# A change to a kernel

A Trainium2 kernel in raw Bass. Each change is traced through the code before it is run; then its result is given, and at the end why.

## The inputs

The reference program's inputs, by name, type and shape:

~~~text
x: float32 [3125, 64]
src: int32 [103125]
dst: int32 [103125]
edge_attr_3: float32 [103125, 3]
L0_gnn_W: float32 [64, 64]
L0_gnn_c: float32 [1]
L1_gnn_W: float32 [64]
L1_gnn_a: float32 [128]
L2_gnn_Wd1: float32 [3, 64]
L2_gnn_bd1: float32 [64]
L2_gnn_g1: float32 [64]
L2_gnn_b1: float32 [64]
L2_gnn_Wd2: float32 [64, 64]
L2_gnn_bd2: float32 [64]
L2_gnn_g2: float32 [64]
L2_gnn_b2: float32 [64]
L2_gnn_W1: float32 [64, 64]
L2_gnn_W2: float32 [64, 64]
L2_gnn_W3: float32 [64, 64]
L3_gnn_W1_l: float32 [64, 128]
L3_gnn_W1_r: float32 [64, 128]
L3_gnn_b1: float32 [128]
L3_gnn_W3_l: float32 [128, 64]
L3_gnn_W3_r: float32 [128, 64]
L3_gnn_b3: float32 [64]
~~~

## The kernel

This version passes the check below. Parts that the changes do not touch are left out, as marked.

~~~python
from contextlib import ExitStack
import concourse.bass as bass
import numpy as np
from concourse import mybir
P = 128
N = 3125
E = 103125
F = 64
NBK = -(-N // P)
NP = NBK * P
PADN = NP - 1
CT = 4
NCH = -(-E // (2 * CT * P))
NT = 2 * CT * NCH
HT = NT // 2
EP = NT * P
NG = -(-NT // P)
BANK = 512
SPANS = [(k * BANK, min(BANK, NP - k * BANK)) for k in range(-(-NP // BANK))]
# ... lines 20 to 23 left out
AX = mybir.AxisListType
# ... lines 25 to 27 left out
I32 = mybir.dt.int32
def tools(nc, ctx):
# ... lines 30 to 34 left out
    def sb(name, shape, dt=F32):
        return ctx.enter_context(nc.sbuf_tensor(name, shape, dt))
    def ps(name, shape):
        return ctx.enter_context(nc.psum_tensor(name, shape, F32))
    def sem(name, pool_dma=False):
        if pool_dma:
            return nc.alloc_semaphore(name)
        used.append(ctx.enter_context(nc.semaphore(name)))
        return used[-1]
# ... lines 44 to 53 left out
    steps = {}
# ... lines 55 to 63 left out
        then = Count(dve, step)
        V, TS = nc.vector, nc.vector.tensor_scalar
# ... lines 66 to 88 left out
NPW = P // WIN
# ... lines 90 to 95 left out
HI = NITEM // 2
def edge_tables(nc, d, k):
    with ExitStack() as ctx:
        sb, ps, sem = tools(nc, ctx)
# ... lines 100 to 107 left out
        ends = sb("end_rows", [P, 2, P])
# ... lines 109 to 127 left out
        prod = sb("wd1_prod", [F, 10])
        gram = sb("wd1_gram", [P, 10])
        tps = ctx.enter_context(nc.psum_tensor("tps", [P, 2, 4, BANK], F32))
        loaded = sem("ends_loaded")
        dl_loaded = sem("dst_loaded")
        stored = sem("starts_stored")
        ready_f = sem("ends_float")
        turned = sem("ends_turned")
# ... lines 136 to 144 left out
        prods = sem("wd1_prods")
# ... lines 146 to 157 left out
        with nc.Block() as block:
# ... lines 159 to 175 left out
                nc.tensor.matmul(tps[:, 0, 0, 0:2], k["upper"][0:WPART, :], rng[0:WPART, 2:4], start=True, stop=True)
                nc.tensor.matmul(tps[:, 0, 0, 2:3], k["ones"][0:WPART, :], rng[0:WPART, 2:3], start=True,
                                 stop=True).then_inc(started, 1)
# ... lines 179 to 200 left out
                nc.tensor.matmul(tps[:, 1, 1, 0:10], k["ones"][0:F, :], prod[:, :], start=True,
                                 stop=True).then_inc(gram_ready, 1)
            @block.scalar
            def _(act):
                nc.scalar.preload_act_table_set("natural_log_exp_and_others")
                act.wait_ge(formed, 1)
                nc.scalar.activation(form[:, 0, :], form[:, 0, :], ACT.Ln, bias=k["eps"][:, 0:1]).then_inc(lned, 1)
                act.wait_ge(lned, 1)
                nc.scalar.activation(form[:, 3, :], form[:, 0, :], ACT.Exp, scale=-0.5).then_inc(rooted, 1)
            @block.vector
            def _(dve):
# ... lines 212 to 214 left out
                then(V.tensor_copy(ends[:, 0, :], k["ident"][:, 0:1].to_broadcast([P, P])))
                then(V.tensor_copy(ends[:, 1, :], k["ident"][:, P - 1:P].to_broadcast([P, P])))
# ... lines 217 to 263 left out
                both = [tps[:, j, 2:4, 0:HI] for j in range(2)]
# ... lines 265 to 351 left out
def constants(nc, k):
    with ExitStack() as ctx:
        _, _, sem = tools(nc, ctx)
# ... lines 355 to 360 left out
        with nc.Block() as block:
            @block.gpsimd
            def _(pool):
                G = nc.gpsimd
                G.iota(ioi[:, :], pattern=[[1, NP]], base=-SHIFT, channel_multiplier=0).then_inc(io_made, 1)
                G.iota(iop[:, :], pattern=[[1, P]], base=0, channel_multiplier=0).then_inc(io_made, 1)
                G.iota(iob[:, :], pattern=[[1, NITEM]], base=0, channel_multiplier=0).then_inc(io_made, 1)
                G.iota(iot[:, :], pattern=[[P, NG]], base=0, channel_multiplier=1).then_inc(io_made, 1)
                G.iota(iow[:, :], pattern=[[WIN, 2], [WIN * WPART, 2]], base=0, channel_multiplier=WIN).then_inc(io_made, 1)
# ... lines 370 to 374 left out
                def where(name, op, fill, base, pattern, mult):
                    return G.affine_select(out=k[name][:, :], in_=k[name][:, :], compare_op=op, fill=fill, base=base,
                                           pattern=pattern, channel_multiplier=mult)
# ... lines 378 to 380 left out
                where("half_sel", ALU.is_ge, 0.0, 0, [[1, P]], -F).then_inc(made, 1)
# ... lines 382 to 384 left out
            def _(dve):
                dve.wait_ge(io_made, 5)
                nc.vector.tensor_copy(k["iota16"][:, :], ioi[:, :])
                nc.vector.tensor_copy(k["iota_blk"][:, :], iop[:, :])
                nc.vector.tensor_copy(k["iota_item"][:, :], iob[:, :])
                nc.vector.tensor_copy(k["tile_no"][:, :], iot[:, :])
                nc.vector.tensor_copy(k["win_first"][:, :], iow[:, :])
EPS = 1e-15
CLIP = 0.98
LN_EPS = 1e-5
# ... lines 395 to 401 left out
        self.eng, self.sem, self.n, self.at = eng, sem, 0, {}
    def __call__(self, ins, name=None):
        self.mark(ins, name)
        self.eng.wait_ge(self.sem, self.n)
    def mark(self, ins, name=None):
        self.n += 1
        ins.then_inc(self.sem, 1)
        if name:
            self.at[name] = self.n
def over_blocks(eng, body):
    with eng.Fori(0, NBK // 2) as h:
        body(h, 0)
# ... lines 414 to 420 stand in the diff
                                   k["ident"][:, :])
    last.then_inc(last_sem, 1)
def back_blocks(pe, nc, k, psum, cols, width, last_sem):
    for b in range(NBK):
        last = nc.tensor.transpose(psum[:, b // 7, (b % 7) * width:(b % 7 + 1) * width],
                                   cols[0:width, b * P:(b + 1) * P], k["ident"][0:width, 0:width])
    last.then_inc(last_sem, 1)
def norm_sq(nc, then, out, v, sq, name=None):
    then(nc.vector.tensor_tensor(sq[:, :, :], v, v, ALU.mult))
    then(nc.vector.tensor_reduce(out, sq[:, :, :], AX.X, ALU.add), name)
def limit_norm(nc, then, v, nrm, t, lim, c2=None):
# ... lines 432 to 445 left out
    then(nc.vector.scalar_tensor_tensor(out=out, in0=out, scalar=0.5, in1=small, op0=ALU.mult, op1=ALU.subtract))
# ... lines 447 to 449 left out
def layernorm_stats(nc, then, v, sq, m, var, name):
    then(nc.vector.tensor_reduce(m, v, AX.X, ALU.add))
    then(nc.vector.tensor_scalar(m, m, 1 / F, None, ALU.mult))
    then(nc.vector.tensor_tensor(v, v, spread(m), ALU.subtract))
    then(nc.vector.tensor_tensor(sq[:, :, :], v, v, ALU.mult))
    then(nc.vector.tensor_reduce(var, sq[:, :, :], AX.X, ALU.add))
    then(nc.vector.tensor_scalar(var, var, 1 / F, LN_EPS, ALU.mult, ALU.add), name)
def hyperbolic_nodes(nc, d, k):
    with ExitStack() as ctx:
        sb, ps, sem = tools(nc, ctx)
# ... lines 460 to 465 left out
        col = sb("n_col", [P, 14, NBK])
        ss, nr, t1, t2, th, pn, at, small, lnp, lnm, y, nu, by, lim = (col[:, i, :] for i in range(14))
        pt = ps("n_pt", [P, 7, BANK])
        loaded, dsem, asem = sem("l0_loaded"), sem("l0_dve"), sem("l0_act")
        turned, evac, prod, aug_turned, aug_evac = (sem(f"l0_{x}") for x in
# ... lines 471 to 473 left out
        NS = len(SPANS)
        with nc.Block() as block:
            @block.sync
            def _(sp):
                sp.dma_start(c1, d["c"].unsqueeze(0).to_broadcast([P, 1])).then_inc(loaded, 16)
                sp.dma_start(x[:, :, :], d["x"].rearrange("(b p) f -> p b f", p=P)).then_inc(loaded, 16)
                sp.dma_start(W[:, :], d["W0"]).then_inc(loaded, 16)
            steps = {}
# ... lines 482 to 559 left out
            def _(act):
                at_ = steps["dve"]
# ... lines 562 to 589 left out
            def _(pe):
                at_ = steps["dve"]
                def turn(i, nodes, width, turned_):
                    for b in range(4 * i, min(NBK, 4 * i + 4)):
                        last = nc.tensor.transpose(pt[0:width, i, (b % 4) * P:(b % 4 + 1) * P], nodes[:, b, 0:width],
                                                   k["ident"][:, :])
                    last.then_inc(turned_, 1)
# ... lines 597 to 616 left out
def pair_distances(nc, d, k):
    with ExitStack() as ctx:
        sb, ps, sem = tools(nc, ctx)
# ... lines 620 to 637 left out
        lhs_ready, loaded, stored, fixed, penned, leasted = (
            [sem(f"pd_{x}{s}") for s in range(2)]
            for x in ("lhs_ready", "loaded", "stored", "fixed", "penned", "leasted"))
        prods, clipped, raised, lowered, topped = (
            sem(f"pd_{x}") for x in ("prods", "clipped", "raised", "lowered", "topped"))
        top_far, top_turned, top_taken, top_near, top_rooted, diag, row, row_out = (
            sem(f"pd_{x}") for x in ("top_far", "top_turned", "top_taken", "top_near", "top_rooted", "diag", "row",
                                     "row_out"))
        NS = len(SPANS)
# ... lines 647 to 669 left out
            def _(pool):
                def left(h, s):
                    pool.wait_ge(prods, 2 * NS * h)
                    nc.gpsimd.tensor_copy(lhs[:, s, :], k["hT"][0:W66, 1, bass.ds((2 * h + s) * P, P)])\
                      .then_inc(lhs_ready[s], 1)
                over_blocks(pool, left)
# ... lines 676 to 703 left out
                    nc.tensor.matmul(dn[:, b % 2, 0:P], k["ones"][:, :], dg[:, b % 2, :],
                                     start=True, stop=True).then_inc(row, 1)
# ... lines 706 to 780 left out
                V.tensor_scalar(off[:, :], k["ident"][:, :], -1.0, 1.0, ALU.mult, ALU.add).then_inc(not_diag, 1)
                V.tensor_scalar(self_near[:, :], k["ident"][:, :], SELF_NEAR, None, ALU.mult).then_inc(not_diag, 1)
                V.tensor_scalar(far[:, :], k["ident"][:, :], BIG, None, ALU.mult).then_inc(not_diag, 1)
# ... lines 784 to 824 left out
                    V.tensor_scalar(dg[:, b % 2, :], k["ident"][:, :], topc[:, 0, b:b + 1], None,
                                    ALU.mult).then_inc(diag, 1)
def zero_sums(nc, k, acc, rows):
    for i, (a, w) in enumerate(SPANS):
        last = nc.tensor.matmul(acc[0:rows, i, 0:w], k["zeros"][:, 0:rows], k["zeros"][:, 0:w],
                                start=True, stop=False, skip_group_check=True)
# ... lines 831 to 833 left out
        sb, ps, sem = tools(nc, ctx)
# ... lines 835 to 840 left out
        near_loaded, cnt_loaded, zed, exped, val_ready, summed = (
            [sem(f"ns_{x}{s}") for s in range(2)]
            for x in ("near_loaded", "cnt_loaded", "zed", "exped", "val_ready", "summed"))
# ... lines 844 to 847 left out
            def _(sp):
                def load(h, s):
                    rows = bass.ds((2 * h + s) * P, P)
                    sp.wait_ge(zed[s], 2 * h)
                    sp.dma_start(near[:, s, :], d["near"][rows, :]).then_inc(near_loaded[s], 16)
                    for c in range(2):
                        sp.wait_ge(weighed[s][c], h)
                    sp.dma_start(cnt[:, s, :], d["counts"][rows, :]).then_inc(cnt_loaded[s], 16)
                over_blocks(sp, load)
            @block.gpsimd
            def _(pool):
                def body(h, s):
                    pool.wait_ge(summed[s], 2 * h)
                    nc.gpsimd.tensor_copy(val[:, s, :].unsqueeze(1), k["val"][:, bass.ds(2 * h + s, 1), 0:W65])\
                      .then_inc(val_ready[s], 1)
                over_blocks(pool, body)
# ... lines 864 to 899 left out
            def _(pe):
                zero_sums(nc, k, acc, W65)
                over_blocks(pe, lambda h, s: add_weighed(nc, pe, h, s, acc, val, w_, weighed, val_ready, summed))
                nc.tensor.matmul(acc[0:1, 6, BANK - 1:BANK], k["zeros"][:, 0:1], k["zeros"][:, 0:1],
                                 start=False, stop=True, skip_group_check=True).then_inc(done, 1)
# ... lines 905 to 920 left out
        sb, ps, sem = tools(nc, ctx)
        v = sb("eh_v", [P, NBK, F])
        t = sb("eh_t", [P, NBK, F])
        col = sb("eh_col", [P, 7, NBK])
        den, ss, nr, t1, th, t2, zn = (col[:, i, :] for i in range(7))
        pb = ps("eh_pb", [P, 4, BANK])
        back, dsem, asem = sem("eh_back"), sem("eh_dve"), sem("eh_act")
        x = k["x"]
        rc, irc, c2lim = (k["cc"][:, i:i + 1] for i in (1, 2, 3))
        steps = {}
        with nc.Block() as block:
            @block.tensor
            def _(pe):
                back_blocks(pe, nc, k, pb, k["sums"], W65, back)
# ... lines 935 to 978 left out
                act.wait_ge(dsem, at_["var"])
# ... lines 980 to 982 left out
        sb, ps, sem = tools(nc, ctx)
# ... lines 984 to 988 left out
        copied, loaded, compared, reduced, summed, kept = (
            sem(f"te_{x}") for x in ("copied", "loaded", "compared", "reduced", "summed", "kept"))
# ... lines 991 to 1004 left out
            def _(dve):
                dve.wait_ge(loaded, 32)
                nc.vector.tensor_tensor(falls[:, :], prev[:, :], cur[:, :], ALU.is_gt).then_inc(compared, 1)
                dve.wait_ge(compared, 1)
                nc.vector.tensor_reduce(fall[:, :], falls[:, :], AX.X, ALU.add).then_inc(reduced, 1)
                dve.wait_ge(summed, 1)
                nc.vector.tensor_copy(k["unsorted"][:, :], fp[:, 0:1]).then_inc(kept, 1)
            @block.tensor
            def _(pe):
                pe.wait_ge(reduced, 1)
                nc.tensor.matmul(fp[:, 0:1], fall[:, :], k["ones"][:, 0:1], start=True, stop=True).then_inc(summed, 1)
def sort_edges(nc, d, k):
    with ExitStack() as ctx:
        sb, ps, sem = tools(nc, ctx)
# ... lines 1019 to 1023 left out
        base = sb("so_base", [P, NP])
# ... lines 1025 to 1028 left out
        before = sb("so_before", [P, P], F16)
# ... lines 1030 to 1035 left out
        loaded, made, masks_ready, step, shifted = (
            sem(f"so_{x}") for x in ("loaded", "made", "masks_ready", "step", "shifted"))
# ... lines 1038 to 1149 left out
def counts(nc, d, k):
    with ExitStack() as ctx:
        sb, ps, sem = tools(nc, ctx)
# ... lines 1153 to 1166 left out
        drained, stored, halved, half_stored = (
            [sem(f"{x}{s}") for s in range(2)]
            for x in ("banks_drained", "counts_stored", "counts_halved", "halves_stored"))
        with nc.Block() as block:
# ... lines 1171 to 1187 left out
                V.tensor_copy(k["deg"][:, :], acc[:, 0, 0:NBK])
# ... lines 1189 to 1260 left out
            def _(pool):
# ... lines 1262 to 1264 left out
                G.affine_select(out=sel[:, :, :], in_=sel[:, :, :], compare_op=ALU.is_ge, fill=0.0, base=0,
                                pattern=[[P, NPW], [-NPW, P]], channel_multiplier=1).then_inc(sel_made, 1)
                pool.wait_ge(sel_made, 2)
                G.affine_select(out=sel[:, :, :], in_=sel[:, :, :], compare_op=ALU.is_ge, fill=0.0, base=NPW - 1,
                                pattern=[[-P, NPW], [NPW, P]], channel_multiplier=-1).then_inc(sel_made, 1)
# ... lines 1270 to 1275 left out
    act.wait_ge(dsem, at_["var"])
    nc.scalar.sqrt(nr, var).then_inc(asem, 1)
def attention_rows(nc, d, k):
    with ExitStack() as ctx:
        sb, ps, sem = tools(nc, ctx)
# ... lines 1281 to 1288 left out
        loaded, dsem, turned, evac, prod = (sem(f"ar_{x}") for x in ("loaded", "dve", "turned", "evac", "prod"))
        steps = {}
        with nc.Block() as block:
            @block.sync
            def _(sp):
                sp.dma_start(wrow[:, :], d["W1"].unsqueeze(0).to_broadcast([P, F])).then_inc(loaded, 16)
                sp.dma_start(a2row[:, :], d["a1"][F:2 * F].unsqueeze(0).to_broadcast([P, F])).then_inc(loaded, 16)
                sp.dma_start(a1[:, :], d["a1"][0:F].unsqueeze(1)).then_inc(loaded, 16)
# ... lines 1297 to 1310 left out
            def _(pe):
                pe.wait_ge(dsem, steps["dve"]["h"])
                turn_blocks(pe, nc, k, pt, k["val"], F, turned)
                pe.wait_ge(evac, 1)
                for i, (a, w) in enumerate(SPANS):
                    last = nc.tensor.matmul(pt[:, i, 0:w], a1b[:, :], hT[:, a:a + w], start=True, stop=True)
                last.then_inc(prod, 1)
            @block.scalar
            def _(act):
                act.wait_ge(turned, 1)
                for i, (a, w) in enumerate(SPANS):
                    last = nc.scalar.copy(hT[:, a:a + w], pt[0:F, i, 0:w])
                last.then_inc(evac, 1)
                act.wait_ge(prod, 1)
                for i, (a, w) in enumerate(SPANS):
                    nc.scalar.copy(k["toprow"][:, a:a + w], pt[:, i, 0:w])
def score_sums(nc, d, k):
    with ExitStack() as ctx:
        sb, ps, sem = tools(nc, ctx)
# ... lines 1330 to 1334 left out
        loaded, relued, added, exped, val_ready, summed = (
# ... lines 1336 to 1340 left out
        with nc.Block() as block:
            @block.sync
            def _(sp):
                def load(h, s):
                    for c in range(2):
                        sp.wait_ge(weighed[s][c], h)
                    sp.dma_start(cnt[:, s, :], d["counts"][bass.ds((2 * h + s) * P, P), :]).then_inc(loaded[s], 16)
                over_blocks(sp, load)
            @block.gpsimd
            def _(pool):
                def body(h, s):
                    pool.wait_ge(summed[s], 2 * h)
                    nc.gpsimd.tensor_copy(val[:, s, :].unsqueeze(1), k["val"][:, bass.ds(2 * h + s, 1), 0:W65])\
                      .then_inc(val_ready[s], 1)
                over_blocks(pool, body)
            @block.scalar
            def _(act):
                def relu(h, s, c):
# ... lines 1359 to 1361 left out
                    nc.scalar.activation(z[:, s, cs], k["toprow"][:, cs], ACT.Relu, scale=0.8,
                                         bias=k["sdst"][:, 0, bass.ds(2 * h + s, 1)]).then_inc(relued[s], 1)
                def exp(h, s, c):
# ... lines 1365 to 1367 left out
                    nc.scalar.activation(z[:, s, cs], z[:, s, cs], ACT.Exp,
                                         bias=k["sdst"][:, 1, bass.ds(2 * h + s, 1)]).then_inc(exped[s], 1)
# ... lines 1370 to 1382 left out
            def _(dve):
# ... lines 1384 to 1388 left out
                def weigh(h, s, c):
# ... lines 1390 to 1392 left out
                    dve.wait_ge(summed[s], 2 * h)
# ... lines 1394 to 1405 left out
            def _(pe):
                zero_sums(nc, k, acc, W65)
                over_blocks(pe, lambda h, s: add_weighed(nc, pe, h, s, acc, val, w_, weighed, val_ready, summed))
                nc.tensor.matmul(acc[0:1, 6, BANK - 1:BANK], k["zeros"][:, 0:1], k["zeros"][:, 0:1],
                                 start=False, stop=True, skip_group_check=True).then_inc(done, 1)
def end_attention(nc, d, k):
    with ExitStack() as ctx:
        sb, ps, sem = tools(nc, ctx)
        v = sb("ea_v", [P, NBK, F])
        t = sb("ea_t", [P, NBK, F])
        xT = sb("ea_xT", [F, NP])
        w123 = sb("ea_w123", [F, 3 * F])
# ... lines 1418 to 1442 stand in the diff
                    rows = pb[:, g, 0:(hi - lo) * W65].rearrange("p (b f) -> p b f", f=W65)
                    then(nc.vector.tensor_tensor(den[:, lo:hi], rows[:, :, F], k["is_pad"][:, lo:hi], ALU.add))
                    then(nc.vector.reciprocal(den[:, lo:hi], den[:, lo:hi]))
                    then(nc.vector.tensor_tensor(v[:, lo:hi, :], rows[:, :, 0:F],
                                                 den[:, lo:hi].unsqueeze(2).to_broadcast([P, hi - lo, F]), ALU.mult))
                elu(nc, then, lambda: dve.wait_ge(asem, 1), v[:, :, :], t[:, :, :])
                then(nc.vector.tensor_tensor(x[:, :, :], x[:, :, :], v[:, :, :], ALU.add))
                layernorm_stats(nc, then, x[:, :, :], t, t1, t2, "var")
# ... lines 1451 to 1494 stand in the diff
def quarter(h, s):
    block = (h >> 1).with_bounds(min_val=0, max_val=NBK - 1) if not isinstance(h, int) else h >> 1
    first = (h & 1).with_bounds(min_val=0, max_val=1) if not isinstance(h, int) else h & 1
    n = (QT0, QT1)[s]
    return bass.ds(block * P, P), bass.ds(first * (2 * QT0 * P) + s * QT0 * P, n * P), n
def edge_softmax(nc, d, k):
    with ExitStack() as ctx:
        sb, ps, sem = tools(nc, ctx)
        idx = sb("es_idx", [P, 2, 2, CT], I32)
# ... lines 1504 to 1513 left out
        s0 = sb("es_s0", [P, 2, BANK])
        s1 = sb("es_s1", [P, 2, BANK])
# ... lines 1516 to 1525 left out
        idx_ready, stored, pen_loaded, turned3, tops_stored = (
            [sem(f"es_{x}{s}") for s in range(2)]
            for x in ("idx_ready", "stored", "pen_loaded", "turned3_", "tops_stored"))
        gathered = [sem(f"es_gathered{s}", pool_dma=True) for s in range(2)]
# ... lines 1530 to 1541 left out
        pb = ps("en_pb", [P, 2, BANK])
        pv = ps("en_pv", [P, BANK])
        a_loaded = [sem(f"en_a_loaded{s}") for s in range(2)]
        lin_a, geld1, lin_b, sqd, var, lned, rstd, normed, geld2 = (
            sem(f"en_{x}") for x in ("lin_a", "geld1", "lin_b", "sqd", "var", "lned", "rstd", "normed", "geld2"))
        LAST = NCH - 1
        def steps(eng, step):
# ... lines 1549 to 1554 left out
        with nc.Block() as block:
# ... lines 1556 to 1648 left out
                        last = nc.tensor.transpose(w2p[:, t * P:(t + 1) * P], got[:, s, t, 0:4 * F:2], k["ident"][:, :])
# ... lines 1650 to 1652 left out
                        last = nc.tensor.transpose(w3p[:, t * P:(t + 1) * P], got[:, s, t, 1:4 * F:2], k["ident"][:, :])
# ... lines 1654 to 1672 left out
                            last = nc.tensor.transpose(to[:, i, :, :], x[:, s, t * P:(t + 1) * P], k["ident"][:, :])
# ... lines 1674 to 1733 left out
                nc.vector.tensor_copy(id16[:, :], k["ident"][:, :]).then_inc(id_made, 1)
# ... lines 1735 to 1774 left out
            def _(act):
# ... lines 1776 to 1779 left out
                def square(n, s):
                    act.wait_ge(lin_b, n + 1)
                    nc.scalar.activation(sq[:, :], pb[:, s, :], ACT.Square, bias=pc[:, 4:5]).then_inc(sqd, 1)
                def root(n):
                    act.wait_ge(var, n + 1)
# ... lines 1785 to 1799 left out
                def rows_to(h, s):
                    c = 2 * h + s
                    act.wait_ge(stored[s], 16 * 2 * h)
# ... lines 1803 to 1806 left out
                def counts_to(h, s):
# ... lines 1808 to 1812 left out
                    nc.scalar.copy(cout[:, s, 0:n * P], cp[:, 0:n * P]).then_inc(c_copied, 1)
# ... lines 1814 to 1831 left out
                gelu1(1)
                log_and_exp()
                root(0)
                square(1, 1)
                gelu2(0, 0)
                gelu1(2)
                log_and_exp()
                steps(act, step)
                rows_to(NCH // 2, 0)
# ... lines 1841 to 1871 stand in the diff
            def _(sp):
                sp.dma_start(mid[:, :], d["rows"][EP // 2 - 1:EP // 2, :].to_broadcast([P, ROW])).then_inc(loaded, 16)
                sp.dma_start(tops[:, 1:3], d["top_plane"][:, EP // 2 - 2:EP // 2]).then_inc(loaded, 16)
                sp.dma_start(lasts[:, 1:3], d["lg_plane"][:, EP // 2 - 2:EP // 2]).then_inc(loaded, 16)
            @block.vector
            def _(dve):
# ... lines 1878 to 1913 stand in the diff
                then(TT(l2[:, :, :], l2[:, :, :], a[:, :, :], ALU.subtract))
# ... lines 1915 to 1962 stand in the diff
                act.wait_ge(dsem, at_["shifts"])
                nc.scalar.activation(a[:, :, :], a[:, :, :], ACT.Exp).then_inc(asem, 1)
                nc.scalar.activation(b_[:, :, :], b_[:, :, :], ACT.Exp).then_inc(asem, 1)
                act.wait_ge(dsem, at_["var"])
                nc.scalar.sqrt(nr, t2).then_inc(asem, 1)
HID = 2 * F
FIVE = 5
assert NBK % FIVE == 0
def over_fives(eng, body):
    with eng.Fori(0, NBK // FIVE) as h:
        for s in range(FIVE):
# ... lines 1974 to 1984 left out
def sum_neighbours(nc, d, k, tag, val, agg):
    with ExitStack() as ctx:
        sb, ps, sem = tools(nc, ctx)
# ... lines 1988 to 1993 left out
        loaded, turned, copied, summed, taken = (
            [sem(f"{tag}_{x}{s}") for s in range(FIVE)] for x in ("loaded", "turned", "copied", "summed", "taken"))
        rest = agg
        split, two, opened = sem(f"{tag}_split"), sem(f"{tag}_two"), sem(f"{tag}_opened")
        NS = len(SPANS)
# ... lines 1999 to 2004 left out
        with nc.Block() as block:
            @block.scalar
            def _(act):
                def copies(small):
                    def load(h, s):
                        rows = bass.ds((FIVE * h + s) * P, P)
                        act.wait_ge((summed if small else turned)[s], (1 if small else NS) * h)
                        act.sem_inc(opened, 1)
                        act.dma_start((ct16 if small else cnt)[:, s, :],
                                      d["turned" if small else "counts"][rows, :]).then_inc(loaded[s], 16)
                    def copy(h, s):
                        act.wait_ge(summed[s], h)
                        for i, (a, w) in enumerate(SPANS):
                            act.wait_ge(turned[s], NS * h + i + 1)
                            nc.scalar.copy(ct[:, s, a:a + w], tp[:, i % 3, 0:w]).then_inc(copied[s], 1)
# ... lines 2020 to 2032 left out
            def _(pe):
                def turn(h, s):
# ... lines 2035 to 2091 left out
def sage_values(nc, d, k):
    with ExitStack() as ctx:
        sb, ps, sem = tools(nc, ctx)
# ... lines 2095 to 2097 left out
        step, turned = sem("sv_step"), sem("sv_turned")
        steps = {}
# ... lines 2100 to 2106 left out
                then(V.tensor_tensor(high[:, :], high[:, :], k["deg"][:, :], ALU.add))
# ... lines 2108 to 2115 left out
            def _(pe):
                pe.wait_ge(step, steps["dve"]["most"])
                nc.tensor.matmul(row[0:1, 0:P], most[:, 0:1], k["ident"][:, :],
                                 start=True, stop=True).then_inc(turned, 1)
def sage_hidden(nc, d, k):
    with ExitStack() as ctx:
        sb, ps, sem = tools(nc, ctx)
# ... lines 2123 to 2126 left out
        w1 = sb("sh_w1", [2 * F, HID])
        w3 = sb("sh_w3", [HID, 2 * F])
        b1 = sb("sh_b1", [P, HID])
        col = sb("sh_col", [P, 2, NBK])
        ss, nr = (col[:, i, :] for i in range(2))
        pt = ps("sh_pt", [P, 7, BANK])
        loaded, dsem, asem, turned, evac, prod, kept = (
            sem(f"sh_{x}") for x in ("loaded", "dve", "act", "turned", "evac", "prod", "kept"))
        steps = {}
        with nc.Block() as block:
            @block.sync
            def _(sp):
                sp.dma_start(w1[0:F, :], d["W1_l"]).then_inc(loaded, 16)
                sp.dma_start(w1[F:2 * F, :], d["W1_r"]).then_inc(loaded, 16)
                sp.dma_start(w3[:, 0:F], d["W3_l"]).then_inc(loaded, 16)
                sp.dma_start(w3[:, F:2 * F], d["W3_r"]).then_inc(loaded, 16)
                sp.dma_start(b1[:, :], d["sb1"].unsqueeze(0).to_broadcast([P, HID])).then_inc(loaded, 16)
# ... lines 2144 to 2166 left out
            def _(act):
                at_ = steps["dve"]
# ... lines 2169 to 2184 left out
            def _(pe):
                at_ = steps["dve"]
                pe.wait_ge(loaded, 80)
                for r, (rows, w, name) in enumerate(((mxn, w1, "mxn"), (hid, w3, "hid"))):
                    pe.wait_ge(dsem, at_[name])
                    turn_blocks(pe, nc, k, pt, rows, P, turned)
                    pe.wait_ge(evac, r + 1)
# ... lines 2192 to 2194 left out
                    last.then_inc(prod, 1)
def sage_out(nc, d, k):
    with ExitStack() as ctx:
        sb, ps, sem = tools(nc, ctx)
        b3 = sb("so_b3", [P, F])
        t = sb("so_t", [P, NBK, F])
        col = sb("so_col", [P, 3, NBK])
        nr, t1, t2 = (col[:, i, :] for i in range(3))
        loaded, dsem, asem, stored = (sem(f"so_{x}") for x in ("loaded", "dve", "act", "stored"))
        x, agg = k["x"], k["agg"]
        steps = {}
        whole = N // P
        with nc.Block() as block:
            @block.vector
            def _(dve):
# ... lines 2210 to 2218 left out
                dve.wait_ge(asem, 1)
# ... lines 2220 to 2222 left out
            def _(act):
                finish_norm(nc, act, dsem, steps["dve"], asem, nr, t2)
            @block.sync
            def _(sp):
                sp.dma_start(b3[:, :], d["sb3"].unsqueeze(0).to_broadcast([P, F])).then_inc(loaded, 16)
                sp.wait_ge(dsem, steps["dve"]["x"])
                sp.dma_start(d["out"][0:whole * P, :].rearrange("(b p) f -> p b f", p=P),
                             x[:, 0:whole, :]).then_inc(stored, 16)
                sp.dma_start(d["out"][whole * P:N, :], x[0:N - whole * P, whole, :]).then_inc(stored, 16)
                sp.wait_ge(stored, 32)
def graph_net_kernel(nc, d):
    for name, shape, dt in (("near", (NP, NP), F32),
                            ("counts_part", (NP * NPW, PART), F32), ("attrs", (8, EP // 2), F32),
                            ("halves_part", (NP * NPW, PART), BF16), ("turned", (NP, NP), BF16),
                            ("starts", (2, EP // 2 + 1), BF16), ("lg_plane", (P, EP // 2), F32), ("w23", (NP, 2 * F), F32), ("top_plane", (P, EP // 2), F32),
                            ("rows", (EP, ROW), F32), ("src", (EP,), I32), ("dst", (EP + 1,), I32),
                            ("attr8", (8, EP // 2), F32)):
        d[name] = nc.dram_tensor(name, shape, dt, kind="Internal").ap()
    d["counts"] = d["counts_part"].rearrange("(r q) n -> r (q n)", q=NPW)
    d["halves"] = d["halves_part"].rearrange("(r q) n -> r (q n)", q=NPW)
    k = {}
    with ExitStack() as ctx:
        def keep(stack, *what):
            for name, shape, dt in what:
# ... lines 2247 to 2253 stand in the diff
             ("avg", [P, P], F32), ("pc", [P, 5], F32), ("eps", [P, 1], F32))
        with ExitStack() as build:
            keep(build, ("iota16", [P, NP], F16), ("iota_blk", [P, P], F16), ("iota_item", [P, NITEM], F32),
                 ("tile_no", [P, NG], F32))
            constants(nc, k)
            take_edges(nc, d, k)
            sort_edges(nc, d, k)
            keep(build, ("row_key", [P, NITEM], F32), ("col_key", [P, NITEM], F32), ("places", [1, NITEM], I32),
                 ("newest", [1, NBATCH], I32),
                 ("drops", [1, NW], I32))
# ... lines 2264 to 2290 left out
def kernel(**inputs):
# ... lines 2292 to 2294 left out
    src = np.full((EP,), PADN, np.int32)
# ... lines 2296 to 2316 left out
~~~

## The check

Each version is built for the chip and then run in the instruction-level simulator with its race detector on. The run must end, and the outputs must be finite and agree with the reference within bounds. A version can fail by a data race, a semaphore race, a deadlock, NaN or inf, wrong values, a read of memory that it has not written, or a refusal by the build. The simulator fills memory that was never written with NaN and refuses most reads of bytes that still belong to an earlier tile.

## Change 1, to the kernel above

~~~diff
--- before.py
+++ after.py
@@ -414,7 +414,7 @@
         body(h, 1)
     body(NBK // 2, 0)
 def spread(col, w=F):
-    return col.unsqueeze(2).to_broadcast([P, NBK, w])
+    return col.unsqueeze(2).to_broadcast([P, col.shape[1], w])
 def turn_blocks(pe, nc, k, psum, nodes, width, last_sem):
     for b in range(NBK):
         last = nc.tensor.transpose(psum[0:width, b // 4, (b % 4) * P:(b % 4 + 1) * P], nodes[:, b, 0:width],
@@ -1418,25 +1418,65 @@
         w23 = sb("ea_w23", [P, NBK, 2 * F])
         col = sb("ea_col", [P, 4, NBK])
         den, nr, t1, t2 = (col[:, i, :] for i in range(4))
+        ecol = sb("ea_ends_col", [P, 4, NBK])
+        cum, first, e1, e2 = (ecol[:, i, :] for i in range(4))
+        zf = sb("ea_zf", [P, NBK])
+        planei = sb("ea_plane_i", [P, 1], I32)
+        plane = sb("ea_plane", [P, 1])
+        there = sb("ea_there", [P, 1])
         pb = ps("ea_pb", [P, 7, BANK])
-        back, dsem, asem, loaded, turned, evac, prod, kept, stored = (
-            sem(f"ea_{x}") for x in ("back", "dve", "act", "loaded", "turned", "evac", "prod", "kept",
-                                     "stored"))
-        x = k["x"]
+        pe_ = ps("ea_ends_p", [P, BANK])
+        back, dsem, asem, loaded, turned, evac, prod, kept, w1_kept, stored, degs, summed, iotad = (
+            sem(f"ea_{x}") for x in ("back", "dve", "act", "loaded", "turned", "evac", "prod", "kept", "w1_kept",
+                                     "stored", "degs", "summed", "iotad"))
+        x, deg = k["x"], k["deg"]
+        last_, stra, has = (k["ends"][:, i, :] for i in range(3))
+        MID = float(EP // 2)
         steps = {}
-        NROUND = -(-NBK // 14)
+        NS = len(SPANS)
+        blocks_of = lambda i: (4 * i, min(NBK, 4 * i + 4))
         with nc.Block() as block:
             @block.sync
             def _(sp):
                 for i, n in enumerate(("W2_1", "W2_2", "W2_3")):
                     sp.dma_start(w123[:, i * F:(i + 1) * F], d[n]).then_inc(loaded, 16)
-                sp.wait_ge(kept, 4 * NROUND)
-                sp.dma_start(d["w23"].rearrange("(b p) f -> p b f", p=P), w23[:, :, :]).then_inc(stored, 16)
-                sp.wait_ge(stored, 16)
+                for i in range(NS):
+                    b0, b1 = blocks_of(i)
+                    sp.wait_ge(kept, 2 * i + 2)
+                    sp.dma_start(d["w23"].rearrange("(b p) f -> p b f", p=P)[:, b0:b1, :], w23[:, b0:b1, :])\
+                      .then_inc(stored, 16)
+                sp.wait_ge(stored, 16 * NS)
+            @block.gpsimd
+            def _(pool):
+                nc.gpsimd.iota(planei[:, :], pattern=[[1, 1]], base=0, channel_multiplier=EP // 2).then_inc(iotad, 1)
             @block.vector
             def _(dve):
                 then = Count(dve, dsem)
                 steps["dve"] = then.at
+                V, TT, TS = nc.vector, nc.vector.tensor_tensor, nc.vector.tensor_scalar
+                dve.wait_ge(degs, 1)
+                then(V.memset(zf[:, :], 0.0))
+                then(V.tensor_copy(e2, pe_[:, NBK:2 * NBK]))
+                then(V.tensor_tensor_scan(e1, e2, zf[:, :], 0.0, ALU.add, ALU.add))
+                then(TT(e1, e1, e2, ALU.subtract))
+                then(TT(cum, e1, pe_[:, 0:NBK], ALU.add))
+                then(TS(last_, cum, -1.0, None, ALU.add))
+                then(TS(e1, last_, 0.0, None, ALU.max))
+                then(V.tensor_copy(k["ends_idx"][:, 0:NBK], e1))
+                then(TT(first, cum, deg[:, :], ALU.subtract))
+                then(TS(has, deg[:, :], 1.0, None, ALU.min))
+                then(TS(stra, first, MID, None, ALU.is_lt))
+                then(TS(e2, last_, MID, None, ALU.is_ge))
+                then(TT(stra, stra, e2, ALU.mult))
+                then(TT(stra, stra, has, ALU.mult))
+                then(TT(e2, stra, last_, ALU.mult))
+                then(V.tensor_reduce(there[:, :], e2, AX.X, ALU.add), "there")
+                dve.wait_ge(iotad, 1)
+                then(V.tensor_copy(plane[:, :], planei[:, :]))
+                dve.wait_ge(summed, 1)
+                then(TS(there[:, :], pe_[:, 2 * NBK:2 * NBK + 1], -MID, 0.0, ALU.add, ALU.max))
+                then(TT(plane[:, :], plane[:, :], there[:, :], ALU.add))
+                then(V.tensor_copy(k["ends_idx"][:, NBK:NBK + 1], plane[:, :]))
                 dve.wait_ge(back, 1)
                 for g in range(4):
                     lo, hi = 7 * g, min(NBK, 7 * g + 7)
@@ -1451,44 +1491,73 @@
                 dve.wait_ge(asem, 2)
                 then(nc.vector.reciprocal(t1, nr))
                 then(nc.vector.tensor_tensor(x[:, :, :], x[:, :, :], spread(t1), ALU.mult), "x")
+                for i in range(NS):
+                    b0, b1 = blocks_of(i)
+                    dve.wait_ge(prod, i + 1)
+                    if b1 - b0 == 4:
+                        V.tensor_copy(k["w1x"][:, b0:b1, :].rearrange("p (n q) f -> p n q f", q=2),
+                                      pb[:, 2 + 2 * (i % 2):4 + 2 * (i % 2), 0:6 * F]
+                                      .rearrange("p n (q f) -> p n q f", q=2)[:, :, :, 0:F]).then_inc(w1_kept, 1)
+                    else:
+                        V.tensor_copy(k["w1x"][:, b0, :], pb[:, 2 + 2 * (i % 2), 0:F]).then_inc(w1_kept, 1)
             @block.scalar
             def _(act):
                 at_ = steps["dve"]
                 act.wait_ge(dsem, at_["elu"])
                 nc.scalar.activation(t[:, :, :], t[:, :, :], ACT.Exp).then_inc(asem, 1)
                 finish_norm(nc, act, dsem, at_, asem, nr, t2)
-                act.wait_ge(turned, 1)
-                for i, (a, w) in enumerate(SPANS):
-                    last = nc.scalar.copy(xT[:, a:a + w], pb[0:F, i, 0:w])
-                last.then_inc(evac, 1)
-                for r in range(NROUND):
-                    act.wait_ge(prod, r + 1)
-                    for j in range(2):
-                        b0, b1 = 14 * r, min(NBK, 14 * r + 14)
-                        for q in range(2):
-                            n = len(range(b0 + q, b1, 2))
-                            src = pb[:, 0:n, q * 3 * F:(q + 1) * 3 * F]
-                            if j == 0:
-                                last = nc.scalar.copy(k["w1x"][:, b0 + q:b1:2, :], src[:, :, 0:F])
-                            else:
-                                last = nc.scalar.copy(w23[:, b0 + q:b1:2, :].rearrange("p b (f c) -> p b c f", c=2),
-                                                      src[:, :, F:3 * F].rearrange("p b (c f) -> p b c f", c=2))
-                            last.then_inc(kept, 1)
+                def evacuate(i):
+                    a, w = SPANS[i]
+                    act.wait_ge(turned, i + 1)
+                    nc.scalar.copy(xT[:, a:a + w], pb[0:F, i % 2, 0:w]).then_inc(evac, 1)
+                def keep(i):
+                    b0, b1 = blocks_of(i)
+                    act.wait_ge(prod, i + 1)
+                    for q in range(2):
+                        n = len(range(b0 + q, b1, 2))
+                        if n:
+                            src = pb[:, 2 + 2 * (i % 2):2 + 2 * (i % 2) + n, q * 3 * F + F:(q + 1) * 3 * F]
+                            last = nc.scalar.copy(w23[:, b0 + q:b1:2, :].rearrange("p b (f c) -> p b c f", c=2),
+                                                  src.rearrange("p b (c f) -> p b c f", c=2))
+                            last.then_inc(kept, 2 if b1 - b0 == 1 else 1)
+                evacuate(0)
+                for i in range(NS):
+                    if i + 1 < NS:
+                        evacuate(i + 1)
+                    keep(i)
             @block.tensor
             def _(pe):
+                nc.tensor.matmul(pe_[:, 0:NBK], k["upper"][:, :], deg[:, :], start=True, stop=True)
+                nc.tensor.matmul(pe_[:, NBK:2 * NBK], k["ones"][:, :], deg[:, :], start=True, stop=True).then_inc(degs, 1)
                 back_blocks(pe, nc, k, pb, k["sums"], W65, back)
+                pe.wait_ge(dsem, steps["dve"]["there"])
+                nc.tensor.matmul(pe_[:, 2 * NBK:2 * NBK + 1], k["ones"][:, :], there[:, :],
+                                 start=True, stop=True).then_inc(summed, 1)
                 pe.wait_ge(dsem, steps["dve"]["x"])
-                turn_blocks(pe, nc, k, pb, x, F, turned)
-                pe.wait_ge(evac, 1)
-                pe.wait_ge(loaded, 48)
-                for r in range(NROUND):
-                    if r:
-                        pe.wait_ge(kept, 4 * r)
-                    for b in range(14 * r, min(NBK, 14 * r + 14)):
-                        i = b - 14 * r
-                        last = nc.tensor.matmul(pb[:, i // 2, (i % 2) * 3 * F:(i % 2 + 1) * 3 * F],
+                def turn(i):
+                    b0, b1 = blocks_of(i)
+                    if i >= 2:
+                        pe.wait_ge(evac, i - 1)
+                    for b in range(b0, b1):
+                        last = nc.tensor.transpose(pb[0:F, i % 2, (b - b0) * P:(b - b0 + 1) * P], x[:, b, :],
+                                                   k["ident"][:, :])
+                    last.then_inc(turned, 1)
+                def product(i):
+                    b0, b1 = blocks_of(i)
+                    pe.wait_ge(evac, i + 1)
+                    if i >= 2:
+                        pe.wait_ge(kept, 2 * (i - 1))
+                        pe.wait_ge(w1_kept, i - 1)
+                    for b in range(b0, b1):
+                        last = nc.tensor.matmul(pb[:, 2 + 2 * (i % 2) + (b - b0) // 2, (b % 2) * 3 * F:(b % 2 + 1) * 3 * F],
                                                 xT[:, b * P:(b + 1) * P], w123[:, :], start=True, stop=True)
                     last.then_inc(prod, 1)
+                turn(0)
+                pe.wait_ge(loaded, 48)
+                for i in range(NS):
+                    if i + 1 < NS:
+                        turn(i + 1)
+                    product(i)
 ROW = 2 * F
 QT0, QT1 = 6, 7
 assert 2 * (QT0 + QT1) == NBK + 1 and NCH >= 4 * NBK
@@ -1841,31 +1910,25 @@
 def end_edges(nc, d, k):
     with ExitStack() as ctx:
         sb, ps, sem = tools(nc, ctx)
-        col = sb("ee_col", [P, 10, NBK])
-        cum, last_, first, stra, has, idf, t1, t2, nr, tot = (col[:, i, :] for i in range(10))
-        idx = sb("ee_idx", [P, NBK], I32)
+        col = sb("ee_col", [P, 3, NBK])
+        t1, t2, nr = (col[:, i, :] for i in range(3))
+        stra, has = (k["ends"][:, i, :] for i in (1, 2))
+        idx, spot = k["ends_idx"][:, 0:NBK], k["ends_idx"][:, NBK:NBK + 1]
         mid = sb("ee_mid", [P, ROW])
         r = sb("ee_r", [P, NBK, ROW])
         l2 = sb("ee_l2", [P, NBK, F])
         a = sb("ee_a", [P, NBK, F])
         b_ = sb("ee_b", [P, NBK, F])
         m = sb("ee_m", [P, NBK, F])
-        zf = sb("ee_zf", [P, NBK])
-        planei = sb("ee_plane_i", [P, 1], I32)
-        plane = sb("ee_plane", [P, 1])
-        there = sb("ee_there", [P, 1])
-        spot = sb("ee_spot", [P, 1], I32)
         tops = sb("ee_tops", [P, 3])
         lasts = sb("ee_lasts", [P, 3])
         diag = sb("ee_diag", [P, 2, F])
         both = sb("ee_both", [P, 2, F])
-        pp = ps("ee_pp", [P, 4, BANK])
-        dsem, asem, loaded, prods, iotad, summed, spread_tops = (
-            sem(f"ee_{x}") for x in ("dve", "act", "loaded", "prods", "iotad", "summed", "spread_tops"))
-        gathered = sem("ee_gathered", pool_dma=True)
+        pp = ps("ee_pp", [P, BANK])
+        dsem, asem, loaded, spread_tops = (sem(f"ee_{x}") for x in ("dve", "act", "loaded", "spread_tops"))
+        gathered = [sem(f"ee_gathered{g}", pool_dma=True) for g in range(NBK // FIVE)]
         top_got = sem("ee_top_got", pool_dma=True)
-        x, w1, deg = k["x"], k["w1x"], k["deg"]
-        MID = float(EP // 2)
+        x, w1 = k["x"], k["w1x"]
         steps = {}
         with nc.Block() as block:
             @block.sync
@@ -1878,36 +1941,13 @@
                 then = Count(dve, dsem)
                 steps["dve"] = then.at
                 V, TT, TS = nc.vector, nc.vector.tensor_tensor, nc.vector.tensor_scalar
-                dve.wait_ge(prods, 1)
-                then(V.memset(zf[:, :], 0.0))
-                then(V.tensor_copy(tot, pp[:, 1, 0:NBK]))
-                then(V.tensor_tensor_scan(t1, tot, zf[:, :], 0.0, ALU.add, ALU.add))
-                then(TT(t1, t1, tot, ALU.subtract))
-                then(TT(cum, t1, pp[:, 0, 0:NBK], ALU.add))
-                then(TS(last_, cum, -1.0, None, ALU.add))
-                then(TS(idf, last_, 0.0, None, ALU.max))
-                then(V.tensor_copy(idx[:, :], idf), "idx")
-                then(TT(first, cum, deg[:, :], ALU.subtract))
-                then(TS(has, deg[:, :], 1.0, None, ALU.min))
-                then(TS(stra, first, MID, None, ALU.is_lt))
-                then(TS(t2, last_, MID, None, ALU.is_ge))
-                then(TT(stra, stra, t2, ALU.mult))
-                then(TT(stra, stra, has, ALU.mult))
-                then(TT(t2, stra, last_, ALU.mult))
-                then(V.tensor_reduce(there[:, :], t2, AX.X, ALU.add), "there")
-                dve.wait_ge(iotad, 1)
-                then(V.tensor_copy(plane[:, :], planei[:, :]))
-                dve.wait_ge(summed, 1)
-                then(TS(there[:, :], pp[:, 2, 0:1], -MID, 0.0, ALU.add, ALU.max))
-                then(TT(plane[:, :], plane[:, :], there[:, :], ALU.add))
-                then(V.tensor_copy(spot[:, :], plane[:, :]), "spot")
                 dve.wait_ge(loaded, 48)
                 dve.wait_ge(top_got, 32)
                 then(TT(tops[:, :], tops[:, :], lasts[:, :], ALU.max))
                 then(TS(diag[:, 0, :], k["ident"][:, F:2 * F], tops[:, 0:1], None, ALU.mult))
                 then(TS(diag[:, 1, :], k["ident"][:, 0:F], tops[:, 2:3], None, ALU.mult), "diag")
                 dve.wait_ge(spread_tops, 1)
-                then(V.tensor_copy(both[:, :, :].rearrange("p a f -> p (a f)"), pp[:, 3, 0:2 * F]))
+                then(V.tensor_copy(both[:, :, :].rearrange("p a f -> p (a f)"), pp[:, 0:2 * F]))
                 m1, m2 = (both[:, i, :].unsqueeze(1).to_broadcast([P, NBK, F]) for i in range(2))
                 then(TT(l2[:, :, :], w1[:, :, :], m2, ALU.add))
                 then(TT(a[:, :, :], w1[:, :, :], m1, ALU.add))
@@ -1915,48 +1955,50 @@
                 then(TS(a[:, :, :], l2[:, :, :], 0.0, -1.0, ALU.max, ALU.mult))
                 then(TS(b_[:, :, :], l2[:, :, :], 0.0, None, ALU.min))
                 then(TT(a[:, :, :], a[:, :, :], spread(stra), ALU.mult), "shifts")
-                dve.wait_ge(gathered, 16 * NBK)
-                s0, s1 = (r[:, :, i * F:(i + 1) * F] for i in range(2))
-                z0, z1 = (mid[:, i * F:(i + 1) * F].unsqueeze(1).to_broadcast([P, NBK, F]) for i in range(2))
                 dve.wait_ge(asem, 2)
                 then(TT(b_[:, :, :], b_[:, :, :], spread(stra), ALU.mult))
-                then(TT(m[:, :, :], s0, a[:, :, :], ALU.mult))
-                then(TT(l2[:, :, :], b_[:, :, :], z0, ALU.mult))
-                then(TT(m[:, :, :], m[:, :, :], l2[:, :, :], ALU.add))
-                then(V.reciprocal(m[:, :, :], m[:, :, :]))
-                then(TT(m[:, :, :], m[:, :, :], spread(has), ALU.mult))
-                then(TT(a[:, :, :], a[:, :, :], s1, ALU.mult))
-                then(TT(b_[:, :, :], b_[:, :, :], z1, ALU.mult))
-                then(TT(a[:, :, :], a[:, :, :], b_[:, :, :], ALU.add))
-                then(TT(a[:, :, :], a[:, :, :], m[:, :, :], ALU.mult))
-                then(TT(x[:, :, :], x[:, :, :], a[:, :, :], ALU.add))
-                layernorm_stats(nc, then, x[:, :, :], a, t1, t2, "var")
+                for g in range(NBK // FIVE):
+                    gs = slice(FIVE * g, FIVE * g + FIVE)
+                    s0, s1 = (r[:, gs, i * F:(i + 1) * F] for i in range(2))
+                    z0, z1 = (mid[:, i * F:(i + 1) * F].unsqueeze(1).to_broadcast([P, FIVE, F]) for i in range(2))
+                    mg, ag, bg, lg_, xg = m[:, gs, :], a[:, gs, :], b_[:, gs, :], l2[:, gs, :], x[:, gs, :]
+                    t1g, t2g = t1[:, gs], t2[:, gs]
+                    then(TT(lg_, bg, z0, ALU.mult))
+                    then(TT(bg, bg, z1, ALU.mult))
+                    dve.wait_ge(gathered[g], 16 * FIVE)
+                    then(TT(mg, s0, ag, ALU.mult))
+                    then(TT(mg, mg, lg_, ALU.add))
+                    then(V.reciprocal(mg, mg))
+                    then(TT(mg, mg, spread(has[:, gs]), ALU.mult))
+                    then(TT(ag, ag, s1, ALU.mult))
+                    then(TT(ag, ag, bg, ALU.add))
+                    then(TT(ag, ag, mg, ALU.mult))
+                    then(TT(xg, xg, ag, ALU.add))
+                    then(V.tensor_reduce(t1g, xg, AX.X, ALU.add))
+                    then(TS(t1g, t1g, 1 / F, None, ALU.mult))
+                    then(TT(xg, xg, spread(t1g), ALU.subtract))
+                    then(TT(ag, xg, xg, ALU.mult))
+                    then(V.tensor_reduce(t2g, ag, AX.X, ALU.add))
+                then(TS(t2, t2, 1 / F, LN_EPS, ALU.mult, ALU.add), "var")
                 dve.wait_ge(asem, 3)
                 then(V.reciprocal(t1, nr))
                 then(TT(x[:, :, :], x[:, :, :], spread(t1), ALU.mult))
             @block.tensor
             def _(pe):
                 at_ = steps["dve"]
-                nc.tensor.matmul(pp[:, 0, 0:NBK], k["upper"][:, :], deg[:, :], start=True, stop=True)
-                nc.tensor.matmul(pp[:, 1, 0:NBK], k["ones"][:, :], deg[:, :], start=True, stop=True).then_inc(prods, 1)
-                pe.wait_ge(dsem, at_["there"])
-                nc.tensor.matmul(pp[:, 2, 0:1], k["ones"][:, :], there[:, :], start=True, stop=True).then_inc(summed, 1)
                 pe.wait_ge(dsem, at_["diag"])
-                nc.tensor.matmul(pp[:, 3, 0:2 * F], k["ones"][:, :], diag[:, :, :].rearrange("p a f -> p (a f)"),
+                nc.tensor.matmul(pp[:, 0:2 * F], k["ones"][:, :], diag[:, :, :].rearrange("p a f -> p (a f)"),
                                  start=True, stop=True).then_inc(spread_tops, 1)
             @block.gpsimd
             def _(pool):
-                nc.gpsimd.iota(planei[:, :], pattern=[[1, 1]], base=0, channel_multiplier=EP // 2).then_inc(iotad, 1)
-                pool.wait_ge(dsem, steps["dve"]["idx"])
+                for got_, plane_ in ((tops, "top_plane"), (lasts, "lg_plane")):
+                    pool.indirect_dma_start(got_[:, 0:1], None,
+                                            d[plane_].rearrange("p (e o) -> (p e) o", o=1),
+                                            bass.IndirectOffsetOnAxis(ap=spot, axis=0)).then_inc(top_got, 16)
                 for b in range(NBK):
                     pool.indirect_dma_start(r[:, b, :], None, d["rows"],
-                                            bass.IndirectOffsetOnAxis(ap=idx[:, b:b + 1], axis=0)).then_inc(gathered, 16)
-                    if b == 4:
-                        pool.wait_ge(dsem, steps["dve"]["spot"])
-                        for got_, plane_ in ((tops, "top_plane"), (lasts, "lg_plane")):
-                            pool.indirect_dma_start(got_[:, 0:1], None,
-                                                    d[plane_].rearrange("p (e o) -> (p e) o", o=1),
-                                                    bass.IndirectOffsetOnAxis(ap=spot[:, 0:1], axis=0)).then_inc(top_got, 16)
+                                            bass.IndirectOffsetOnAxis(ap=idx[:, b:b + 1], axis=0))\
+                        .then_inc(gathered[b // FIVE], 16)
             @block.scalar
             def _(act):
                 at_ = steps["dve"]
@@ -2247,7 +2289,7 @@
                 k[name] = stack.enter_context(nc.sbuf_tensor(name, shape, dt))
         keep(ctx, ("ident", [P, P], F32), ("ones", [P, P], F32), ("upper", [P, P], F32), ("zeros", [P, BANK], F32),
              ("ones16", [P, 2], F16), ("is_pad", [P, NBK], F32), ("half_sel", [2, P], F32),
-             ("win_first", [P, 4], F32),
+             ("win_first", [P, 4], F32), ("ends", [P, 3, NBK], F32), ("ends_idx", [P, NBK + 1], I32),
              ("src_idx", [P, NT + 2 * CT], I32), ("deg", [P, NBK], F32), ("x", [P, NBK, F], F32), ("cc", [P, 5], F32),
              ("unsorted", [1, 1], I32),
              ("many", [1, 1], I32), ("w1x", [P, NBK, F], F32), ("blk1", [8, P], F32), ("blk2", [P, P], F32),
~~~

### Trace

1. The diff in order.
- `spread`: broadcast length becomes `col.shape[1]`.
- `end_attention`, names: adds `ecol`, `zf`, `planei`, `plane`, `there`, one PSUM bank `pe_`, and semaphores `w1_kept`, `degs`, `summed`, `iotad`.
- sync: seven stores of `w23` instead of one.
- gpsimd: an iota into `planei`.
- vector: the end-edge index arithmetic now fills `k["ends"]` and `k["ends_idx"]`, and seven copies fill `k["w1x"]`.
- scalar: `evacuate` and `keep` per span.
- tensor: two degree matmuls, one `there` matmul, and `turn`/`product` per span on `pb` banks 0-1 and 2-5.
- `end_edges`: that arithmetic goes, `pp` shrinks to one bank, `gathered` becomes five semaphores, and the vector tail runs in five groups.
- `graph_net_kernel`: keeps `ends` [P,3,25] F32 and `ends_idx` [P,26] I32.

2. Constants: NBK = 25, NP = 3200, SPANS has 7 entries, so NS = 7. `blocks_of` gives (0,4), (4,8), ... (20,24), (24,25). NBK // FIVE = 5. `spread` with a [P,25] column gives the old shape, and with `has[:, gs]` it gives [P,5,64], matching `mg`.

3. Space. `pb` holds 7 banks and `pe_` one: 8 of 8, which fits. SBUF grows by 300 + 104 bytes for the kept tensors and about 0.5 KiB inside `end_attention`, where much larger tensors already sit. The full total cannot be formed from the printed lines.

4. Early vector part. PE issues `k["upper"]` by `deg` into `pe_[:, 0:25]`, then `k["ones"]` by `deg` into `pe_[:, 25:50]` with `then_inc(degs, 1)`. Could the second `start=True` spoil the first? The Trainium skill's PSUM page says `first_mm` clears written bits and not data, and neither result is accumulated onto. Matmuls complete in order, so `degs` ≥ 1 covers both. `TT(cum, e1, pe_[:, 0:NBK], ALU.add)` has one PSUM input, which is legal. Each step waits through `Count`.

5. Third matmul, into `pe_[:, 50:51]`. PE waits for `at["there"]`, and DVE's reads of `pe_` come before that count. After it DVE only copies `planei` (behind `iotad`) and waits for `summed`. So PE's write and DVE's read of this bank do not overlap, and the rewrite of `there` comes after the matmul that reads it. Circular wait? PE runs `back_blocks` without waiting, then `there`, then increments `summed`; DVE reaches `there` needing only `degs`. No cycle.

6. Is `deg` written by then? `counts` writes it with `V.tensor_copy(k["deg"][:, :], acc[:, 0, 0:NBK])`. The call order is left out, but `score_sums` loads `d["counts"]`, whose maker is `counts`, and `end_attention` uses the resulting sums. The new formulas match the removed ones line for line (`t1`→`e1`, `tot`/`t2`→`e2`, `idf`→`e1`).

7. PE pipeline against ACT. PE order: turn0, turn1, prod0, turn2, prod1, ... turn6, prod5, prod6. ACT order: ev0, ev1, keep0, ev2, keep1, ... ev6, keep5, keep6.
- turn(2) reuses bank 0 after `evac` ≥ 1, that is ev0. turn(6) needs 5, that is ev4, the last reader of bank 0.
- product(2) reuses banks 2-3 after `kept` ≥ 2 and `w1_kept` ≥ 1: keep0 and copy 0. product(6) needs `kept` ≥ 10 and `w1_kept` ≥ 5: keep4 and copy 4. Exact.
- product(i) waits `evac` ≥ i+1 for its own columns of `xT`.
Deadlock? ev(i+1) needs turn(i+1), whose own wait is only for ev(i-1). product(i) needs ev(i) and keep(i-2), both earlier on ACT, and DVE's copy i-2, which waits for product(i-2). It flows.

8. `kept` arithmetic. Spans 0..5: q = 0 and q = 1 each have n = 2, one increment each, so 2 per span. Span 6: q = 0 has n = 1 and adds 2; q = 1 has n = 0 and is skipped. Total 14, and sync waits 2, 4, ... 14. `stored` reaches 16 × 7 and is waited for in full, so partial DMA counts cannot mislead.

9. Placement. Block b goes to bank 2+2(i%2)+(b-b0)//2 at column (b%2)·192; b0 is always even. For i = 3, b = 14: bank 5, column 0. The DVE copy views `0:6*F` as q = 2 pieces of 192 and takes 0:64, giving block b0+2n+q: n = 1, q = 0 is block 14. ACT takes columns q·192+64 to (q+1)·192 for blocks b0+q, b0+q+2. Both are right, and the tail block 24 is at bank 2, column 0.

10. ACT and DVE on one bank. `keep(i)` and copy i both start at `prod` ≥ i+1 and read the same two banks, with nothing between them. Is that a fault? Columns are disjoint and both only read, so no byte depends on an order and no data race exists between them. The PSUM page, however, says a ScalarE read beside a VectorE read of one bank and quadrant raises a collision on the chip. Whether the check's simulator counts read against read is not shown by the printed lines; the check speaks of accesses that race, which ordinarily needs a writer. This stays open as the main risk. PE's product writes meanwhile go to the other pair of banks.

11. `w23` stores: sync waits for both `kept` increments of a span before sending its rows, and ACT then writes other blocks only. Safe.

12. `end_edges`. The gpsimd gathers lost `wait_ge(dsem, ...idx)` and `spot`; the indices are now written in an earlier `nc.Block`, as `x` and `w1x` are. `tops[:, 0:1]` is gathered while sync writes `tops[:, 1:3]`: disjoint. Each `gathered[g]` receives 5 × 16 = 80, and DVE waits 80, the full count. b = 24 uses index 4.

13. Group arithmetic. `lg_ = bg*z0` precedes `bg *= z1`, so no value is lost; `mid` arrived behind `loaded` ≥ 48; `a` and `b_` follow `asem` ≥ 2. `ag` is reused for squares after its addition to `xg`. `t2g` for the five groups fills all 25 columns before `"var"`, on which ACT's sqrt waits; `asem` reaches 3. The result equals `layernorm_stats`.

14. Remaining matmul: `pp[:, 0:128]`, read after `spread_tops`. Legal.

15. Forecast: counts, banks and values agree throughout. The riskiest access is the shared ACT/DVE read in step 10; the reuse of those banks is closed by `pe.wait_ge(kept, 2 * (i - 1))` with `pe.wait_ge(w1_kept, i - 1)`. If it fails, a bank conflict is the likeliest form; a pass is expected.

Verdict before the run: it passes the check (chance of passing: 70 in 100).

### Result

The version failed with a data race.

~~~text
PsumBankConflict: PSUM bank conflict (core 0): Activation READ(ea_pb) and the earlier DVE READ(ea_pb) both use PSUM bank 2, partitions 0-31, and nothing orders them: the earlier instruction is DVE instruction #3096 and engine Activation is only synchronized with DVE instructions through #3095.
Prior Instruction I-4028 : DVE TensorCopy wait:S[ea_prod]>=1 out=[dt.float32@w1x_set:[[1600, 128], [1, 256]]] in=[dt.float32@ea_pb_set+1024:[[3584, 128], [512, 2], [192, 2], [1, 64]]]  update:S[ea_w1_kept]++1
Current Instruction I-4052 : ACT TensorCopy wait:S[ea_prod]>=1 out=[dt.float32@ea_w23_set:[[3200, 128], [256, 2], [1, 2], [2, 64]]] in=[dt.float32@ea_pb_set+1088:[[3584, 128], [512, 2], [1, 128]]]  update:S[ea_kept]++1
~~~

## Why change 1 failed

Another version passed the same check. Against the failing version (the hunks that bear on the fault; one other is left out):

~~~diff
--- before.py
+++ after.py
@@ -1426,15 +1426,25 @@
         there = sb("ea_there", [P, 1])
         pb = ps("ea_pb", [P, 7, BANK])
         pe_ = ps("ea_ends_p", [P, BANK])
-        back, dsem, asem, loaded, turned, evac, prod, kept, w1_kept, stored, degs, summed, iotad = (
-            sem(f"ea_{x}") for x in ("back", "dve", "act", "loaded", "turned", "evac", "prod", "kept", "w1_kept",
-                                     "stored", "degs", "summed", "iotad"))
+        back, dsem, asem, loaded, turned, evac, prod, stored, degs, summed, iotad = (
+            sem(f"ea_{x}") for x in ("back", "dve", "act", "loaded", "turned", "evac", "prod", "stored", "degs",
+                                     "summed", "iotad"))
+        kept = [sem(f"ea_kept_by_{x}") for x in ("scalar", "vector")]
         x, deg = k["x"], k["deg"]
         last_, stra, has = (k["ends"][:, i, :] for i in range(3))
         MID = float(EP // 2)
         steps = {}
         NS = len(SPANS)
         blocks_of = lambda i: (4 * i, min(NBK, 4 * i + 4))
+        def keep(i, copy):
+            b0, b1 = blocks_of(i)
+            for q in range(min(2, b1 - b0)):
+                n = len(range(b0 + q, b1, 2))
+                src = pb[:, 2 + 2 * (i % 2):2 + 2 * (i % 2) + n, q * 3 * F:(q + 1) * 3 * F]
+                copy(k["w1x"][:, b0 + q:b1:2, :], src[:, :, 0:F])
+                last = copy(w23[:, b0 + q:b1:2, :].rearrange("p b (f c) -> p b c f", c=2),
+                            src[:, :, F:3 * F].rearrange("p b (c f) -> p b c f", c=2))
+            return last
         with nc.Block() as block:
             @block.sync
             def _(sp):
@@ -1491,15 +1501,9 @@
                 dve.wait_ge(asem, 2)
                 then(nc.vector.reciprocal(t1, nr))
                 then(nc.vector.tensor_tensor(x[:, :, :], x[:, :, :], spread(t1), ALU.mult), "x")
-                for i in range(NS):
-                    b0, b1 = blocks_of(i)
+                for i in range(1, NS, 2):
                     dve.wait_ge(prod, i + 1)
-                    if b1 - b0 == 4:
-                        V.tensor_copy(k["w1x"][:, b0:b1, :].rearrange("p (n q) f -> p n q f", q=2),
-                                      pb[:, 2 + 2 * (i % 2):4 + 2 * (i % 2), 0:6 * F]
-                                      .rearrange("p n (q f) -> p n q f", q=2)[:, :, :, 0:F]).then_inc(w1_kept, 1)
-                    else:
-                        V.tensor_copy(k["w1x"][:, b0, :], pb[:, 2 + 2 * (i % 2), 0:F]).then_inc(w1_kept, 1)
+                    keep(i, V.tensor_copy).then_inc(kept[1], 1)
             @block.scalar
             def _(act):
                 at_ = steps["dve"]
@@ -1510,21 +1514,13 @@
                     a, w = SPANS[i]
                     act.wait_ge(turned, i + 1)
                     nc.scalar.copy(xT[:, a:a + w], pb[0:F, i % 2, 0:w]).then_inc(evac, 1)
-                def keep(i):
-                    b0, b1 = blocks_of(i)
-                    act.wait_ge(prod, i + 1)
-                    for q in range(2):
-                        n = len(range(b0 + q, b1, 2))
-                        if n:
-                            src = pb[:, 2 + 2 * (i % 2):2 + 2 * (i % 2) + n, q * 3 * F + F:(q + 1) * 3 * F]
-                            last = nc.scalar.copy(w23[:, b0 + q:b1:2, :].rearrange("p b (f c) -> p b c f", c=2),
-                                                  src.rearrange("p b (c f) -> p b c f", c=2))
-                            last.then_inc(kept, 2 if b1 - b0 == 1 else 1)
                 evacuate(0)
                 for i in range(NS):
                     if i + 1 < NS:
                         evacuate(i + 1)
-                    keep(i)
+                    if i % 2 == 0:
+                        act.wait_ge(prod, i + 1)
+                        keep(i, nc.scalar.copy).then_inc(kept[0], 1)
             @block.tensor
             def _(pe):
                 nc.tensor.matmul(pe_[:, 0:NBK], k["upper"][:, :], deg[:, :], start=True, stop=True)
@@ -1546,8 +1542,7 @@
                     b0, b1 = blocks_of(i)
                     pe.wait_ge(evac, i + 1)
                     if i >= 2:
-                        pe.wait_ge(kept, 2 * (i - 1))
-                        pe.wait_ge(w1_kept, i - 1)
+                        pe.wait_ge(kept[i % 2], i // 2)
                     for b in range(b0, b1):
                         last = nc.tensor.matmul(pb[:, 2 + 2 * (i % 2) + (b - b0) // 2, (b % 2) * 3 * F:(b % 2 + 1) * 3 * F],
                                                 xT[:, b * P:(b + 1) * P], w123[:, :], start=True, stop=True)
~~~

After `product(i)` increments `prod`, two engines wait for the same value: DVE's `dve.wait_ge(prod, i + 1)` before its copy to `k["w1x"]`, and ACT's `act.wait_ge(prod, i + 1)` in `keep(i)`. Both then read `pb[:, 2 + 2 * (i % 2)...]`: DVE columns 0-63 of each 192, ACT columns 64-191. For i = 0 both take banks 2 and 3. The message names that pair, I-4028 and I-4052, both on `S[ea_prod]>=1`, in bank 2, partitions 0-31. No wait lies between them: `kept` and `w1_kept` are waited for by PE, and `kept` by sync, but by neither reader.

The rule is in the message and in the Trainium skill's PSUM page: two engines on one bank and quadrant collide, ScalarE read against VectorE read included, at disjoint columns too.

The repair gives each span to one engine: `for i in range(1, NS, 2)` on DVE, `if i % 2 == 0` on ACT. Odd spans sit in banks 4-5, even ones in 2-3, so the two never share a bank; PE's `pe.wait_ge(kept[i % 2], i // 2)` guards reuse. That cures it.

A run on the chip would be harmed too: by that page overlapping reads raise `PSUM_COLLISION` and mostly return wrong data.

The trace in hindsight. Step 10 found the exact pair and the exact rule, then set it aside: "Whether the check's simulator counts read against read is not shown". It assumed that a race "ordinarily needs a writer", and its "no data race exists between them" is false by the result. The PSUM page it cited measures ScalarE-read with VectorE-read as an error on every execute, and both waits on `prod` at i + 1 were printed with nothing between them, so the missing order was certain from the code, and by that page it is a fault on the chip. The removed code had ACT alone make both copies out of `pb` after `prod`, which is what had protected that place.

Step 15 then said that banks agree throughout and expected a pass, which the verdict put at 70, with this risk still open; it leaned on `pe.wait_ge(kept, 2 * (i - 1))` with `pe.wait_ge(w1_kept, i - 1)`, which order PE behind the readers and not the readers against each other. The counts in steps 7 to 9 hold.

To carry over. When a change splits one PSUM evacuation between ScalarE and VectorE, check that the two never hold the same bank and quadrant without a wait between them, even when both only read and their columns are disjoint.
